# GpSimd masking of the attention probabilities: semaphore accounting per head pair, a small scratch operation, and constant setup

A Trainium2 kernel in raw Bass, reviewed for correctness before it was run.

## The reference

~~~python
import numpy as np
import jax
import jax.numpy as jnp
def _softmax(x, axis=-1):
    return jax.nn.softmax(x, axis=axis)
def _gelu(x):
    return jax.nn.gelu(x, approximate=True)
def _silu(x):
    return jax.nn.silu(x)
def _sigmoid(x):
    return jax.nn.sigmoid(x)
def _layernorm(x, axis=-1, eps=1e-05):
    m = jnp.mean(x, axis=axis, keepdims=True)
    v = jnp.var(x, axis=axis, keepdims=True)
    return (x - m) / jnp.sqrt(v + eps)
def _scatter_add(tgt, idx, src, axis=0):
    return tgt.at[idx].add(src)
def _segment_sum(src, seg, n):
    return jax.ops.segment_sum(src, seg, n)
kernel_name = 'mk_seq_postln_d1_jaxref_r4_29c227'
def setup_inputs(seed: int=0):
    np.random.seed(seed)
    _w = jnp.asarray
    def _L0_attn_setup():
        import jax, jax.numpy as jnp
        import numpy as np
        import math
        B, N, D, H = (1, 1024, 256, 16)
        HS = D // H
        NEG_INF = -10000.0
        key = jax.random.key(seed)
        k1, k2, k3, k4, k5 = jax.random.split(key, 5)
        return {'encodings': jax.random.normal(k1, (B, N, D), dtype=jnp.float32), 'attn_W': jax.random.normal(k2, (D, 3 * D), dtype=jnp.float32) * 0.02, 'attn_b': jax.random.normal(k3, (3 * D,), dtype=jnp.float32) * 0.02, 'out_W': jax.random.normal(k4, (D, D), dtype=jnp.float32) * 0.02, 'out_b': jax.random.normal(k5, (D,), dtype=jnp.float32) * 0.02}
    _L0_attn_in = _L0_attn_setup()
    def _L0_ffn_setup():
        import jax, jax.numpy as jnp
        import numpy as np
        B, N, D = (4, 1024, 256)
        E, K, H, ITERS = (8, 2, 64, 2)
        DT = 0.1
        C = 2 * D
        def _gelu(x):
            return jax.nn.gelu(x, approximate=False)
        def _inl(ctrl, xs, vs, mu):
            a, b, g = jnp.split(ctrl, 3, axis=-1)
            v_next = jax.nn.sigmoid(a) * vs - jax.nn.softplus(b) * (xs - mu)
            x_next = xs + DT * jax.nn.sigmoid(g) * v_next
            return (x_next, v_next)
        def _experts(ctx, idx, w1, b1, w2, b2):
            out = jnp.zeros((ctx.shape[0], w2.shape[2]), ctx.dtype)
            for e in range(E):
                h = _gelu(ctx @ w1[e] + b1[e])
                o = h @ w2[e] + b2[e]
                out = out + jnp.where((idx == e)[:, None], o, jnp.float32(0))
            return out
        def _forward(x, integration_weight, mu, router_w1, router_b1, router_w2, router_b2, halt_w1, halt_b1, halt_w2, halt_b2, expert_w1, expert_b1, expert_w2, expert_b2, shared_w1, shared_b1, shared_w2, shared_b2, shared_weight, refine_w1, refine_b1, refine_w2, refine_b2):
            b, n, d = x.shape
            xf = x.reshape(b * n, d)
            logits = _gelu(xf @ router_w1 + router_b1) @ router_w2 + router_b2
            probs = jax.nn.softmax(logits, axis=-1)
            topk_p, topk_i = jax.lax.top_k(probs, K)
            topk_p = topk_p / jnp.sum(topk_p, axis=-1, keepdims=True)
            flat_idx = topk_i.reshape(-1)
            flat_w = topk_p.reshape(-1, 1)
            v = jnp.zeros_like(xf)
            integrated = xf
            for _ in range(ITERS):
                ctx = jnp.concatenate([integrated, v], axis=-1)
                shared_ctrl = _gelu(ctx @ shared_w1 + shared_b1) @ shared_w2 + shared_b2
                x_sh, v_sh = _inl(shared_ctrl, integrated, v, mu)
                sw = jax.nn.sigmoid(shared_weight)
                ctx_e = jnp.repeat(ctx, K, axis=0)
                x_e = jnp.repeat(integrated, K, axis=0)
                v_e = jnp.repeat(v, K, axis=0)
                ctrl = _experts(ctx_e, flat_idx, expert_w1, expert_b1, expert_w2, expert_b2)
                x_r, v_r = _inl(ctrl, x_e, v_e, mu)
                x_r = (x_r * flat_w).reshape(-1, K, d).sum(axis=1)
                v_r = (v_r * flat_w).reshape(-1, K, d).sum(axis=1)
                x_next = sw * x_sh + (1.0 - sw) * x_r
                v_next = sw * v_sh + (1.0 - sw) * v_r
                halt = jax.nn.sigmoid(_gelu(integrated @ halt_w1 + halt_b1) @ halt_w2 + halt_b2)
                integrated = integrated + halt * (x_next - integrated)
                v = v + halt * (v_next - v)
            refined = _gelu(integrated @ refine_w1 + refine_b1) @ refine_w2 + refine_b2
            out = xf + integration_weight * refined
            return out.reshape(b, n, d)
        key = jax.random.key(seed)
        ks = jax.random.split(key, 12)
        rn = lambda k, s, sc=0.02: jax.random.normal(k, s, dtype=jnp.float32) * sc
        z = lambda s: jnp.zeros(s, jnp.float32)
        return {'x': jax.random.normal(ks[0], (B, N, D), dtype=jnp.float32), 'integration_weight': jnp.full((D,), 0.5, jnp.float32), 'mu': z((D,)), 'router_w1': rn(ks[1], (D, D // 4)), 'router_b1': z((D // 4,)), 'router_w2': rn(ks[2], (D // 4, E)), 'router_b2': z((E,)), 'halt_w1': rn(ks[3], (D, D // 4)), 'halt_b1': z((D // 4,)), 'halt_w2': rn(ks[4], (D // 4, 1)), 'halt_b2': z((1,)), 'expert_w1': rn(ks[5], (E, C, H)), 'expert_b1': z((E, H)), 'expert_w2': rn(ks[6], (E, H, 3 * D)), 'expert_b2': z((E, 3 * D)), 'shared_w1': rn(ks[7], (C, H)), 'shared_b1': z((H,)), 'shared_w2': rn(ks[8], (H, 3 * D)), 'shared_b2': z((3 * D,)), 'shared_weight': jnp.float32(0.5), 'refine_w1': rn(ks[9], (D, 2 * D)), 'refine_b1': z((2 * D,)), 'refine_w2': rn(ks[10], (2 * D, D)), 'refine_b2': z((D,))}
    _L0_ffn_in = _L0_ffn_setup()
    _d = {'L0_attn_encodings': _L0_attn_in['encodings'], 'L0_attn_attn_W': _L0_attn_in['attn_W'], 'L0_attn_attn_b': _L0_attn_in['attn_b'], 'L0_attn_out_W': _L0_attn_in['out_W'], 'L0_attn_out_b': _L0_attn_in['out_b'], 'L0_ffn_integration_weight': _L0_ffn_in['integration_weight'], 'L0_ffn_mu': _L0_ffn_in['mu'], 'L0_ffn_router_w1': _L0_ffn_in['router_w1'], 'L0_ffn_router_b1': _L0_ffn_in['router_b1'], 'L0_ffn_router_w2': _L0_ffn_in['router_w2'], 'L0_ffn_router_b2': _L0_ffn_in['router_b2'], 'L0_ffn_halt_w1': _L0_ffn_in['halt_w1'], 'L0_ffn_halt_b1': _L0_ffn_in['halt_b1'], 'L0_ffn_halt_w2': _L0_ffn_in['halt_w2'], 'L0_ffn_halt_b2': _L0_ffn_in['halt_b2'], 'L0_ffn_expert_w1': _L0_ffn_in['expert_w1'], 'L0_ffn_expert_b1': _L0_ffn_in['expert_b1'], 'L0_ffn_expert_w2': _L0_ffn_in['expert_w2'], 'L0_ffn_expert_b2': _L0_ffn_in['expert_b2'], 'L0_ffn_shared_w1': _L0_ffn_in['shared_w1'], 'L0_ffn_shared_b1': _L0_ffn_in['shared_b1'], 'L0_ffn_shared_w2': _L0_ffn_in['shared_w2'], 'L0_ffn_shared_b2': _L0_ffn_in['shared_b2'], 'L0_ffn_shared_weight': _L0_ffn_in['shared_weight'], 'L0_ffn_refine_w1': _L0_ffn_in['refine_w1'], 'L0_ffn_refine_b1': _L0_ffn_in['refine_b1'], 'L0_ffn_refine_w2': _L0_ffn_in['refine_w2'], 'L0_ffn_refine_b2': _L0_ffn_in['refine_b2']}
    _x0 = _d['L0_attn_encodings']
    _d['L0_attn_encodings'] = jax.random.normal(jax.random.fold_in(jax.random.key(seed), 1), (8, 512, 256), dtype=_x0.dtype)
    del _x0
    return _d
def reference(L0_attn_encodings, L0_attn_attn_W, L0_attn_attn_b, L0_attn_out_W, L0_attn_out_b, L0_ffn_integration_weight, L0_ffn_mu, L0_ffn_router_w1, L0_ffn_router_b1, L0_ffn_router_w2, L0_ffn_router_b2, L0_ffn_halt_w1, L0_ffn_halt_b1, L0_ffn_halt_w2, L0_ffn_halt_b2, L0_ffn_expert_w1, L0_ffn_expert_b1, L0_ffn_expert_w2, L0_ffn_expert_b2, L0_ffn_shared_w1, L0_ffn_shared_b1, L0_ffn_shared_w2, L0_ffn_shared_b2, L0_ffn_shared_weight, L0_ffn_refine_w1, L0_ffn_refine_b1, L0_ffn_refine_w2, L0_ffn_refine_b2):
    def _L0_attn_ref(encodings, attn_W, attn_b, out_W, out_b):
        import jax, jax.numpy as jnp
        import numpy as np
        import math
        B, N, D, H = (1, 1024, 256, 16)
        HS = D // H
        NEG_INF = -10000.0
        b, n, d = encodings.shape
        qkv = encodings @ attn_W + attn_b
        qkv = qkv.reshape(b, n, H, 3 * HS).transpose(0, 2, 1, 3)
        q, k, v = jnp.split(qkv, 3, axis=-1)
        scores = jnp.einsum('bhki,bhqi->bhkq', k, q) / math.sqrt(HS)
        mask = jnp.arange(n)[:, None] <= jnp.arange(n)[None, :]
        scores = jnp.where(mask, scores, jnp.float32(NEG_INF))
        prob = jax.nn.softmax(scores, axis=2)
        combined = jnp.einsum('bhkq,bhkl->bhql', prob, v)
        out = combined.transpose(0, 2, 1, 3).reshape(b, n, d)
        return out @ out_W + out_b
    def _L0_ffn_ref(x, integration_weight, mu, router_w1, router_b1, router_w2, router_b2, halt_w1, halt_b1, halt_w2, halt_b2, expert_w1, expert_b1, expert_w2, expert_b2, shared_w1, shared_b1, shared_w2, shared_b2, shared_weight, refine_w1, refine_b1, refine_w2, refine_b2):
        import jax, jax.numpy as jnp
        import numpy as np
        B, N, D = (4, 1024, 256)
        E, K, H, ITERS = (8, 2, 64, 2)
        DT = 0.1
        C = 2 * D
        def _gelu(x):
            return jax.nn.gelu(x, approximate=False)
        def _inl(ctrl, xs, vs, mu):
            a, b, g = jnp.split(ctrl, 3, axis=-1)
            v_next = jax.nn.sigmoid(a) * vs - jax.nn.softplus(b) * (xs - mu)
            x_next = xs + DT * jax.nn.sigmoid(g) * v_next
            return (x_next, v_next)
        def _experts(ctx, idx, w1, b1, w2, b2):
            out = jnp.zeros((ctx.shape[0], w2.shape[2]), ctx.dtype)
            for e in range(E):
                h = _gelu(ctx @ w1[e] + b1[e])
                o = h @ w2[e] + b2[e]
                out = out + jnp.where((idx == e)[:, None], o, jnp.float32(0))
            return out
        def _forward(x, integration_weight, mu, router_w1, router_b1, router_w2, router_b2, halt_w1, halt_b1, halt_w2, halt_b2, expert_w1, expert_b1, expert_w2, expert_b2, shared_w1, shared_b1, shared_w2, shared_b2, shared_weight, refine_w1, refine_b1, refine_w2, refine_b2):
            b, n, d = x.shape
            xf = x.reshape(b * n, d)
            logits = _gelu(xf @ router_w1 + router_b1) @ router_w2 + router_b2
            probs = jax.nn.softmax(logits, axis=-1)
            topk_p, topk_i = jax.lax.top_k(probs, K)
            topk_p = topk_p / jnp.sum(topk_p, axis=-1, keepdims=True)
            flat_idx = topk_i.reshape(-1)
            flat_w = topk_p.reshape(-1, 1)
            v = jnp.zeros_like(xf)
            integrated = xf
            for _ in range(ITERS):
                ctx = jnp.concatenate([integrated, v], axis=-1)
                shared_ctrl = _gelu(ctx @ shared_w1 + shared_b1) @ shared_w2 + shared_b2
                x_sh, v_sh = _inl(shared_ctrl, integrated, v, mu)
                sw = jax.nn.sigmoid(shared_weight)
                ctx_e = jnp.repeat(ctx, K, axis=0)
                x_e = jnp.repeat(integrated, K, axis=0)
                v_e = jnp.repeat(v, K, axis=0)
                ctrl = _experts(ctx_e, flat_idx, expert_w1, expert_b1, expert_w2, expert_b2)
                x_r, v_r = _inl(ctrl, x_e, v_e, mu)
                x_r = (x_r * flat_w).reshape(-1, K, d).sum(axis=1)
                v_r = (v_r * flat_w).reshape(-1, K, d).sum(axis=1)
                x_next = sw * x_sh + (1.0 - sw) * x_r
                v_next = sw * v_sh + (1.0 - sw) * v_r
                halt = jax.nn.sigmoid(_gelu(integrated @ halt_w1 + halt_b1) @ halt_w2 + halt_b2)
                integrated = integrated + halt * (x_next - integrated)
                v = v + halt * (v_next - v)
            refined = _gelu(integrated @ refine_w1 + refine_b1) @ refine_w2 + refine_b2
            out = xf + integration_weight * refined
            return out.reshape(b, n, d)
        return _forward(x, integration_weight, mu, router_w1, router_b1, router_w2, router_b2, halt_w1, halt_b1, halt_w2, halt_b2, expert_w1, expert_b1, expert_w2, expert_b2, shared_w1, shared_b1, shared_w2, shared_b2, shared_weight, refine_w1, refine_b1, refine_w2, refine_b2)
    x = L0_attn_encodings
    x = _layernorm(x + _L0_attn_ref(x, L0_attn_attn_W, L0_attn_attn_b, L0_attn_out_W, L0_attn_out_b), axis=-1)
    x = _layernorm(x + _L0_ffn_ref(x, L0_ffn_integration_weight, L0_ffn_mu, L0_ffn_router_w1, L0_ffn_router_b1, L0_ffn_router_w2, L0_ffn_router_b2, L0_ffn_halt_w1, L0_ffn_halt_b1, L0_ffn_halt_w2, L0_ffn_halt_b2, L0_ffn_expert_w1, L0_ffn_expert_b1, L0_ffn_expert_w2, L0_ffn_expert_b2, L0_ffn_shared_w1, L0_ffn_shared_b1, L0_ffn_shared_w2, L0_ffn_shared_b2, L0_ffn_shared_weight, L0_ffn_refine_w1, L0_ffn_refine_b1, L0_ffn_refine_w2, L0_ffn_refine_b2), axis=-1)
    return x
_drawn_inputs = setup_inputs
def setup_inputs(seed=0):
    import zlib
    import numpy as np
    out = dict(_drawn_inputs(seed))
    spreads = {'L0_ffn_integration_weight': (0.5, 0.6),
     'L0_ffn_mu': (0.0, 2.0),
     'L0_ffn_router_b1': (0.0, 2.0),
     'L0_ffn_router_b2': (0.0, 2.0),
     'L0_ffn_halt_b1': (0.0, 2.0),
     'L0_ffn_expert_b1': (0.0, 2.0),
     'L0_ffn_expert_b2': (0.0, 2.0),
     'L0_ffn_shared_b1': (0.0, 2.0),
     'L0_ffn_shared_b2': (0.0, 2.0),
     'L0_ffn_refine_b1': (0.0, 0.8),
     'L0_ffn_refine_b2': (0.0, 0.312)}
    factors = {'L0_attn_attn_W': 4.661,
     'L0_attn_attn_b': 8.0,
     'L0_attn_out_W': 4.148,
     'L0_attn_out_b': 2.901,
     'L0_ffn_router_w1': 55.968,
     'L0_ffn_router_w2': 41.442,
     'L0_ffn_halt_w1': 8.0,
     'L0_ffn_halt_w2': 8.0,
     'L0_ffn_expert_w1': 47.605,
     'L0_ffn_expert_w2': 40.157,
     'L0_ffn_shared_w1': 26.695,
     'L0_ffn_shared_w2': 23.083,
     'L0_ffn_refine_w1': 2.974,
     'L0_ffn_refine_w2': 2.76}
    for name, (base, spread) in spreads.items():
        noise = np.random.default_rng([zlib.crc32(name.encode()), seed]).standard_normal(out[name].shape)
        drawn = base * np.exp(spread * noise) if base else spread * noise
        out[name] = jnp.asarray(drawn.astype(out[name].dtype))
    for name, factor in factors.items():
        out[name] = (out[name] * factor).astype(out[name].dtype)
    return out
~~~

## The kernel before

This version passed the check below.

Parts that the change does not touch are left out, as marked.

~~~python
from contextlib import ExitStack
import concourse.bass as bass
from concourse import mybir
ALU = mybir.AluOpType
ACT = mybir.ActivationFunctionType
AX = mybir.AxisListType
F32 = mybir.dt.float32
BF16 = mybir.dt.bfloat16
F16 = mybir.dt.float16
U32 = mybir.dt.uint32
P = 128
SEQS = 8
TOK = 512
NT = TOK // P
D = 256
KC = D // P
HEADS = 16
HS = D // HEADS
HPC = P // HS
STACK = 6 * HS
QK_SCALE = 1.0 / 4.0
VW = 32
NEG = -1.0e30
EPS = 1e-5
Q_PARTS = (0, 0, 0, 1, 1, 2)
K_PARTS = (0, 1, 2, 0, 1, 0)
E = 8
HID = 64
EC = E * HID // P
FC = EC + 1
HCOLS = FC * P
CTRL = 3 * D
RH = 2 * D
RC = RH // P
DT = 0.1
STREAMS = 3
# ... lines 37 to 44 left out
NORM_STEPS = 6
def norm_buffers(sb, tag):
    shapes = {"stats": [P, NT, 6], "mv": [P, NT, 2], "var": [P, NT], "log": [P, NT], "rstd": [P, NT], "tmp": [P, NT]}
    return {name: sb(f"{tag}_{name}", shape, F32) for name, shape in shapes.items()}
def variance(dve, nc, step, steps, res, n, var_ready):
    v = nc.vector
    for t in range(NT):
        last = v.bn_stats(n["stats"][:, t, :], res[:, t, :])
    last.then_inc(step, 1)
    dve.wait_ge(step, steps.next())
    v.memset(n["tmp"][:], 0.0)
    for t in range(NT):
        last = v.bn_aggr(n["mv"][:, t, :], n["stats"][:, t, :])
    last.then_inc(step, 1)
    dve.wait_ge(step, steps.next())
    v.tensor_scalar(n["var"][:], n["mv"][:, :, 1], EPS, None, ALU.add).then_inc(var_ready, 1)
def reciprocal_root(dve, nc, step, steps, n, rstd_raw, rnd):
    v, y, tmp = nc.vector, n["rstd"][:], n["tmp"][:]
    dve.wait_ge(rstd_raw, rnd + 1)
    v.tensor_tensor(tmp, y, y, ALU.mult).then_inc(step, 1)
    dve.wait_ge(step, steps.next())
    v.tensor_tensor(tmp, tmp, n["var"][:], ALU.mult).then_inc(step, 1)
    dve.wait_ge(step, steps.next())
    v.tensor_scalar(tmp, tmp, -0.5, 1.5, ALU.mult, ALU.add).then_inc(step, 1)
    dve.wait_ge(step, steps.next())
    v.tensor_tensor(y, y, tmp, ALU.mult).then_inc(step, 1)
    dve.wait_ge(step, steps.next())
    steps.end()
def rsqrt_guess(act, nc, n, sems, rnd):
    var_ready, rstd_step, rstd_raw = sems
    act.wait_ge(var_ready, rnd + 1)
    nc.scalar.activation(n["log"][:], n["var"][:], ACT.Ln).then_inc(rstd_step, 1)
    act.wait_ge(rstd_step, rnd + 1)
    nc.scalar.activation(n["rstd"][:], n["log"][:], ACT.Exp, scale=-0.5).then_inc(rstd_raw, 1)
def normalised(nc, out, res, n):
    for t in range(NT):
        last = nc.vector.tensor_scalar(out[:, t, :], res[:, t, :], n["mv"][:, t, 0:1], n["rstd"][:, t:t + 1],
                                       ALU.subtract, ALU.mult)
    return last
def attention(nc, encodings, attn_W, attn_b, out_W, out_b, parts_dram, normed_dram):
    with ExitStack() as ctx:
        def sb(name, shape, dt):
            return ctx.enter_context(nc.sbuf_tensor(name, shape, dt))
        primed = []
        def sem(name, start=0):
            s = ctx.enter_context(nc.semaphore(name))
            if start:
                primed.append((s, start))
            return s
        ps = ctx.enter_context(nc.psum_tensor("att_ps", [P, 8, 512], F32))
        MAIN, MAXIMA, OUTPUTS, TURNED = 4, 4, 6, 7
        wqk = sb("wqk", [P, KC, 2, D], F32)
        wv = sb("wv", [P, KC, D], F32)
        wo = sb("wo", [P, KC, D], F32)
        bias_row = sb("bias_row", [1, 2, D], F32)
        bias_qk = sb("bias_qk", [P, 4], F32)
        bias_v = sb("bias_v", [P, D], F32)
        bias_o = sb("bias_o", [P, D], F32)
        one = sb("one", [1, 2], F32)
        ident = sb("ident", [P, P], F32)
        identb = sb("identb", [P, P], BF16)
        mask_q = sb("mask_q", [P, P], BF16)
        x_in = [sb(f"x_in{p}", [P, NT, D], F32) for p in range(2)]
        xo = [sb(f"xo{p}", [P, NT, D], F32) for p in range(2)]
        xT = sb("xT", [P, KC, TOK], F32)
        qk32 = sb("qk32", [P, 4, TOK], F32)
        parts = sb("parts", [P, 3, 4, TOK], BF16)
        q_stack = [sb(f"q_stack{p}", [STACK + 2, HEADS, TOK], BF16) for p in range(2)]
        k_stack = [sb(f"k_stack{p}", [STACK + 2, HEADS, TOK], BF16) for p in range(2)]
        values = [sb(f"values{p}", [P, NT, HEADS, VW], F32) for p in range(2)]
        probs = sb("probs", [P, 4, 5, TOK], F32)
        neg_max = sb("neg_max", [P, 2 * HEADS, NT], F32)
        max_parts = sb("max_parts", [HEADS * NT, 2, P], BF16)
        heads_out = sb("heads_out", [P, TOK], F32)
        rden = sb("rden", [P, NT, 4], F32)
        attn = sb("attn", [P, NT, D], F32)
        attnT = sb("attnT", [P, KC, TOK], F32)
        res = sb("res", [P, NT, D], F32)
        norm = norm_buffers(sb, "att")
        normed = sb("normed", [P, NT, D], F32)
        weights_in = sem("weights_in")
        const_step = sem("const_step")
        consts = sem("consts")
        bias_ps = sem("bias_ps")
        bias_ok = sem("bias_ok")
        x_full = [sem(f"x_full{p}") for p in range(2)]
        x_added = sem("x_added")
        main_filled = [sem(f"main_filled{i}") for i in range(MAIN)]
        main_freed = [sem(f"main_freed{i}", 1) for i in range(MAIN)]
        max_filled = [sem(f"max_filled{i}") for i in range(2)]
        max_freed = [sem(f"max_freed{i}", 1) for i in range(2)]
        split_step = sem("split_step")
        parts_ready = sem("parts_ready", 1)
        parts_stored = sem("parts_stored", 1)
        stack_full = [[sem(f"stack_full{p}{m}") for m in range(2)] for p in range(2)]
        outputs_filled = sem("outputs_filled")
        turned_filled = sem("turned_filled")
        max_step = sem("max_step")
        max_ready = sem("max_ready", 1)
        max_rows_full = [sem(f"max_rows_full{p}") for p in range(2)]
        probs_masked = sem("probs_masked")
        heads_ready = sem("heads_ready", 1)
        attn_step = sem("attn_step")
        attn_ready = sem("attn_ready", 1)
        res_ready = sem("res_ready")
        norm_step = sem("norm_step")
        norm_sems = (sem("var_ready"), sem("rstd_step"), sem("rstd_raw"))
        normed_ready = sem("normed_ready")
        normed_stored = sem("normed_stored", 1)
        PAIRS = HEADS // 2
        BLOCKS = 5
        MAX_USES = PAIRS * BLOCKS // 2
        MAX_AT = ((0, 1), (2,), (3,), (4,), (5,), (6,), (7,), ())
        WEIGHT_LOADS = KC * 3 + 5
        FRONT = ["x0", "x1", "q0", "q1", "k0", "k1", "v0", "v1"]
        TAIL = ["a0", "a1", "o0", "o1"]
        def fills(tail, front):
            names = []
            for j in range(PAIRS):
                names += [f"e{j}{u}" for u in range(BLOCKS)]
                if tail and j in (1, 2):
                    names += TAIL[2 * j - 2:2 * j]
                if front and j in (2, 3, 4):
                    names += FRONT[2 * j - 4:2 * j - 2]
            return names + (FRONT[6:] if front else [])
        class Step:
            def __init__(self, b, half, p, uses, names):
                self.b, self.half, self.p, self.uses, self.names = b, half, p, uses, names
                self.tail, self.front = "a0" in names and "e00" in names, "x0" in names
            def spot(self, name):
                n = self.names.index(name)
                return n % MAIN, self.uses + n // MAIN
        FIRST = 2 * len(FRONT) // MAIN
        SECOND = FIRST + len(fills(False, True)) // MAIN
        FULL = len(fills(True, True)) // MAIN
        STEP_6 = SECOND + 5 * FULL
        STEP_7 = STEP_6 + len(fills(True, False)) // MAIN
        STEP_8 = STEP_7 + len(fills(True, False)) // MAIN
        def sequences(eng, front, maxima, step, tail):
            for b in range(2):
                front(Step(b - 2, -1, b, b * len(FRONT) // MAIN, FRONT))
            maxima(0, 0, 0)
            step(Step(0, 0, 0, FIRST, fills(False, True)), True)
            with eng.Fori(0, 2) as i:
                step(Step(2 * i + 1, i, 1, 2 * FULL * i + SECOND, fills(True, True)), True)
                step(Step(2 * i + 2, i + 1, 0, 2 * FULL * i + SECOND + FULL, fills(True, True)), True)
            step(Step(5, 2, 1, SECOND + 4 * FULL, fills(True, True)), True)
            step(Step(6, 3, 0, STEP_6, fills(True, False)), True)
            step(Step(7, 3, 1, STEP_7, fills(True, False)), False)
            tail(Step(8, 4, 0, STEP_8, TAIL))
        block = ctx.enter_context(nc.Block())
        x_dram = encodings.rearrange("s (t p) d -> s p t d", p=P)
        normed_out = normed_dram.rearrange("s (t p) d -> s p t d", p=P)
        @block.sync
        def _(sp):
            for s, start in primed:
                sp.sem_inc(s, start)
# ... lines 202 to 220 left out
                    for part in range(3):
                        sp.dma_start(parts_dram[s, half, part].rearrange("m f n -> f m n"),
                                     parts[:, part, 2 * half:2 * half + 2, :]).then_inc(parts_stored, 16)
                sp.wait_ge(parts_stored, 96 * (s + 1) + 1)
            def load_stacks(s, p, m):
                heads = slice(m * HEADS // 2, (m + 1) * HEADS // 2)
                for half, stack, rows in ((0, q_stack[p], Q_PARTS), (1, k_stack[p], K_PARTS)):
                    for j, part in enumerate(rows):
                        sp.dma_start(stack[j * HS:(j + 1) * HS, heads, :],
                                     parts_dram[s, half, part, m].rearrange("(h i) n -> i h n", i=HS)
                                     ).then_inc(stack_full[p][m], 16)
            def front(st):
                store_parts(st.b + 2)
                for m in range(2):
                    load_stacks(st.b + 2, st.p, m)
            def maxima(s, p, nth):
                sp.wait_ge(max_ready, s + 1 + 1)
                for part in range(2):
                    sp.dma_start(q_stack[p][STACK + part:STACK + part + 1, :, :],
                                 max_parts[:, part, :]).then_inc(max_rows_full[p], 16)
            def load_x(s, p):
                sp.wait_ge(x_added, s - 1)
                sp.dma_start(x_in[p][:], x_dram[s]).then_inc(x_full[p], 16)
            def tail(st):
                sp.wait_ge(normed_ready, st.b)
                sp.dma_start(normed_out[st.b - 1], normed[:]).then_inc(normed_stored, 16)
            def step(st, more):
                b, p = st.b, st.p
                if isinstance(b, int) and b == 0:
                    load_x(2, 0)
                if st.tail:
                    tail(st)
                if st.front and not (isinstance(b, int) and b == 5):
                    load_x(b + 3, 1 - p)
                if st.front:
                    store_parts(b + 2)
                    load_stacks(b + 2, p, 0)
                if more:
                    maxima(b + 1, 1 - p, 0)
                if st.front:
                    bank, use = st.spot("e74")
                    sp.wait_ge(main_filled[bank], use + 1)
                    load_stacks(b + 2, p, 1)
            sequences(sp, front, maxima, step, tail)
            sp.wait_ge(normed_stored, 16 * SEQS + 1)
        @block.gpsimd
        def _(pool):
            steps = Steps(0, 0)
            g = nc.gpsimd
            g.memset(ident[:], 1.0).then_inc(const_step, 1)
            pool.wait_ge(const_step, steps.next())
            g.affine_select(out=ident[:], in_=ident[:], compare_op=ALU.is_equal, fill=0.0,
                            base=0, pattern=[[-1, P]], channel_multiplier=1).then_inc(const_step, 1)
            pool.wait_ge(const_step, steps.next())
            g.tensor_copy(identb[:], ident[:]).then_inc(const_step, 1)
            pool.wait_ge(const_step, steps.next())
            for mask, step in ((mask_q, 1),):
                g.memset(mask[:], 0.0).then_inc(const_step, 1)
                pool.wait_ge(const_step, steps.next())
                g.affine_select(out=mask[:], in_=mask[:], compare_op=ALU.is_ge, fill=NEG,
                                base=0, pattern=[[-step, P]], channel_multiplier=step).then_inc(const_step, 1)
                pool.wait_ge(const_step, steps.next())
            g.memset(neg_max[:, HEADS:, :], 0.0).then_inc(const_step, 1)
            pool.wait_ge(const_step, steps.next())
            g.memset(one[:], 1.0).then_inc(consts, 1)
            pool.wait_ge(consts, 1)
            for p in range(2):
                g.memset(values[p][:], 0.0).then_inc(const_step, 1)
                pool.wait_ge(const_step, steps.next())
                g.memset(values[p][:, :, :, HS:HS + 1], 1.0).then_inc(const_step, 1)
                pool.wait_ge(const_step, steps.next())
            g.memset(k_stack[0][STACK:STACK + 2, :, :], 1.0).then_inc(const_step, 1)
            pool.wait_ge(const_step, steps.next())
            g.memset(k_stack[1][STACK:STACK + 2, :, :], 1.0).then_inc(consts, 1)
            pool.wait_ge(consts, 2)
            pool.wait_ge(weights_in, 16 * WEIGHT_LOADS)
            def residual(b, p, nth):
                pool.wait_ge(x_full[p], 16 * (nth + 1))
                if not (isinstance(b, int) and b < 2):
                    pool.wait_ge(res_ready, b - 1)
                g.tensor_tensor(xo[p][:], x_in[p][:], bias_o[:].unsqueeze(1).to_broadcast([P, NT, D]),
                                ALU.add).then_inc(x_added, 1)
            def mask_probs(st, pair):
                for u in range(BLOCKS):
                    bank, use = st.spot(f"e{pair}{u}")
                    pool.wait_ge(main_freed[bank], use + 1 + 1)
                buffer = probs[:, pair % 4]
                for blocks in (buffer[:, :, 0:P], buffer[:, 1:5:3, 3 * P:], buffer[:, 2:3, 2 * P:3 * P]):
                    g.affine_select(out=blocks, in_=blocks, compare_op=ALU.is_ge, fill=0.0, base=0,
                                    pattern=[[0, blocks.shape[1]], [1, P]],
                                    channel_multiplier=-1).then_inc(probs_masked, 1)
            def step(st, more):
                for pair in range(PAIRS):
                    mask_probs(st, pair)
                    if st.tail and more and pair == 3:
                        residual(st.b + 1, 1 - st.p, st.half + st.p)
            residual(0, 0, 0)
            residual(1, 1, 0)
            sequences(pool, lambda st: None, lambda s, p, nth: None, step, lambda st: None)
        @block.scalar
        def _(act):
            nc.scalar.preload_act_table_set("natural_log_exp_and_others")
            act.wait_ge(bias_ps, 1)
            nc.scalar.mul(bias_qk[:, 0:2], ps[:, OUTPUTS, 0:2], QK_SCALE)
            nc.scalar.copy(bias_qk[:, 2:4], ps[:, OUTPUTS, 2:4]).then_inc(bias_ok, 1)
            act.wait_ge(bias_ok, 1)
            def filled(st, name):
                bank, use = st.spot(name)
                act.wait_ge(main_filled[bank], use + 1)
                return ps[:, bank, :], main_freed[bank]
            def turn_x(st):
                src, free = filled(st, "x0")
                nc.scalar.copy(xT[:, 0, :], src).then_inc(free, 1)
            def project(st, kind):
                s = st.b + 2
                if kind == "q":
                    act.wait_ge(parts_ready, 2 * s + 1)
                    act.wait_ge(parts_stored, 96 * s + 1)
                scale = QK_SCALE if kind == "q" else 1.0
                for c in range(KC):
                    m = c + (0 if kind == "q" else KC)
                    src, free = filled(st, f"{kind}{c}")
                    nc.scalar.activation(qk32[:, m, :], src, ACT.Identity, bias=bias_qk[:, m:m + 1], scale=scale)
                    nc.scalar.activation(parts[:, 0, m, :], src, ACT.Identity, bias=bias_qk[:, m:m + 1],
                                         scale=scale).then_inc(free, 1)
            def front(st):
                turn_x(st)
                project(st, "q")
                project(st, "k")
            def maxima(s, p, nth):
                pass
            def heads(b, g):
                act.wait_ge(outputs_filled, 4 * b + g + 1)
                nc.scalar.copy(heads_out[:], ps[:, OUTPUTS, :]).then_inc(heads_ready, 1)
            def turn_attn(st):
                src, free = filled(st, "a0")
                nc.scalar.copy(attnT[:, 0, :], src).then_inc(free, 1)
            def tail(st):
                heads(st.b - 1, 3)
                turn_attn(st)
                rsqrt_guess(act, nc, norm, norm_sems, st.b - 1)
            def step(st, more):
                b = st.b
                for pair in range(PAIRS):
                    if pair in (4, 6):
                        heads(b, pair // 2 - 2)
# ... lines 367 to 384 left out
        def _(dve):
# ... lines 386 to 406 left out
            def take_values(st):
                if isinstance(st.b, int) and st.b == -2:
                    dve.wait_ge(consts, 2)
                for c in range(2):
                    src, free = filled(st, f"v{c}")
                    for t in range(2):
                        last = v.tensor_tensor(
                            values[st.p][:, 2 * c + t, :, 0:HS],
                            src[:, t * D:(t + 1) * D].rearrange("p (h d) -> p h d", d=HS),
                            bias_v[:].rearrange("p (h d) -> p h d", d=HS), ALU.add)
                    last.then_inc(free, 1)
            def front(st):
# ... lines 419 to 444 left out
            def maxima(s, p, nth):
                for pair in range(PAIRS):
                    pair_maxima(s, pair)
                split_maxima(s)
# ... lines 449 to 459 left out
            def residual(st):
                dve.wait_ge(x_added, st.b)
                for u in range(2):
                    src, free = filled(st, f"o{u}")
                    v.tensor_tensor(res[:, 2 * u:2 * u + 2, :], src.rearrange("p (t d) -> p t d", d=D),
                                    xo[1 - st.p][:, 2 * u:2 * u + 2, :], ALU.add).then_inc(free, 1)
                for u in range(2):
                    bank, use = st.spot(f"o{u}")
# ... lines 468 to 480 left out
            def step(st, more):
                b = st.b
                for pair in range(PAIRS):
                    if more:
                        for m in MAX_AT[pair]:
# ... lines 486 to 512 left out
        def _(pe):
# ... lines 514 to 544 left out
                                         xT[:, c, :], start=(c == 0), stop=(c == KC - 1))
                    last.then_inc(done, 1)
            def project_rows(st, name, src, w):
                for u in range(2):
                    dst, done = ring(st, f"{name}{u}")
                    for t in range(2):
                        tok = slice((2 * u + t) * P, (2 * u + t + 1) * P)
                        for c in range(KC):
                            last = t_.matmul(dst[:, t * D:(t + 1) * D], src[:, c, tok], w[:, c, :],
                                             start=(c == 0), stop=(c == KC - 1))
                    last.then_inc(done, 1)
            def front(st):
                turn_x(st)
                project(st, "q")
                project(st, "k")
                project_rows(st, "v", xT, wv)
            def scores(out, stationary, moving, mask, at):
                t_.matmul(out, stationary, moving, start=True, stop=False)
                return t_.matmul(out[:, at:at + P], identb[:], mask, start=False, stop=True)
            def by_query(p, h, i, out):
                return scores(out, q_stack[p][0:STACK, h, i * P:(i + 1) * P], k_stack[p][0:STACK, h, 0:(i + 1) * P],
                              mask_q[:], i * P)
            def by_key(p, h, i, out):
                return t_.matmul(out, k_stack[p][:, h, i * P:(i + 1) * P], q_stack[p][:, h, i * P:TOK],
                                 start=True, stop=True)
            def fill(kind, p, pair, u, bank, blocks):
                four, one_and_three, two = blocks
                h = 2 * pair + u // 3
                if u in (0, 3):
                    return kind(p, h, four, bank)
                if u in (1, 4):
                    for i, cols in one_and_three:
                        last = kind(p, h, i, bank[:, cols])
                    return last
                kind(p, 2 * pair, two, bank[:, 0:2 * P])
                return kind(p, 2 * pair + 1, two, bank[:, 2 * P:])
            def pair_maxima(s, p, nth, pair):
                if pair in (0, PAIRS // 2):
                    pe.wait_ge(stack_full[p][pair // (PAIRS // 2)], 16 * 12 * (nth + 1))
                for u in range(BLOCKS):
                    k = BLOCKS * pair + u
                    pe.wait_ge(max_freed[k % 2], MAX_USES * s + k // 2 + 1)
                    fill(by_query, p, pair, u, ps[:, MAXIMA + k % 2, :],
                         (3, ((0, slice(0, P)), (2, slice(P, 4 * P))), 1)).then_inc(max_filled[k % 2], 1)
            def turn_maxima(s):
                for k in range(2):
                    pe.wait_ge(max_freed[k], MAX_USES * (s + 1) + 1)
                if not (isinstance(s, int) and s == 0):
                    pe.wait_ge(attn_ready, 4 * (s - 1) + 2 + 1)
                t_.transpose(ps[:, TURNED, 0:P], neg_max[:].rearrange("p h t -> p (h t)"),
                             ident[:]).then_inc(turned_filled, 1)
            def maxima(s, p, nth):
                for pair in range(PAIRS):
                    pair_maxima(s, p, nth, pair)
                turn_maxima(s)
            def outputs(st, g, blocks):
                pe.wait_ge(probs_masked, 3 * (PAIRS * st.b + 2 * g + 2))
                if 0 in blocks:
                    pe.wait_ge(heads_ready, 4 * st.b + g + 1)
                for i in blocks:
                    for j in range(4):
                        h, slot = 4 * g + j, (2 * g + j // 2) % 4
                        u0 = 3 * (j % 2)
                        src = {0: (u0, slice(0, TOK)), 1: (u0 + 1, slice(0, 3 * P)),
                               2: (2, slice((j % 2) * 2 * P, (j % 2 + 1) * 2 * P)),
                               3: (u0 + 1, slice(3 * P, TOK))}[i]
                        last = t_.matmul(ps[VW * j:VW * (j + 1), OUTPUTS, i * P:TOK], values[st.p][:, i, h, :],
                                         probs[:, slot, src[0], src[1]], start=(i == 0), stop=(i == NT - 1))
                return last
            def turn_heads(b, g, after_maxima):
                pe.wait_ge(heads_ready, 4 * b + g + 1 + 1)
                if after_maxima:
                    pe.wait_ge(max_ready, b + 2 + 1)
                else:
                    pe.wait_ge(attn_ready, 4 * b + g + 1)
                for t in range(NT):
                    last = t_.transpose(ps[:, TURNED, t * P:(t + 1) * P], heads_out[:, t * P:(t + 1) * P], ident[:])
                last.then_inc(turned_filled, 1)
            def turn_attn(st):
                pe.wait_ge(attn_ready, 4 * st.b + 1)
                turn(st, "a", attn)
            def project_out(st):
                freed(st, "a0")
                freed(st, "a1")
                project_rows(st, "o", attnT, wo)
            def tail(st):
                turn_heads(st.b - 1, 3, False)
                turn_attn(st)
                project_out(st)
            def step(st, more):
                b, p = st.b, st.p
                pe.wait_ge(max_rows_full[p], 32 * (st.half + 1))
                for pair in range(PAIRS):
                    for u in range(BLOCKS):
                        dst, done = ring(st, f"e{pair}{u}")
                        fill(by_key, p, pair, u, dst,
                             (0, ((1, slice(0, 3 * P)), (3, slice(3 * P, TOK))), 2)).then_inc(done, 1)
                    if more:
                        for m in MAX_AT[pair]:
                            pair_maxima(b + 1, 1 - p, st.half + p, m)
                    if st.tail and pair == 0:
                        turn_heads(b - 1, 3, False)
                    if st.tail and pair == 1:
                        turn_attn(st)
                    if st.tail and pair == 2:
                        project_out(st)
                    if st.front and pair == 2:
                        turn_x(st)
                    if st.front and pair == 3:
                        project(st, "q")
                    if st.front and pair == 4:
                        project(st, "k")
                    if pair in (3, 5, 7):
# ... lines 658 to 668 left out
def experts(nc, w, normed_dram, out):
    with ExitStack() as ctx:
        def sb(name, shape, dt):
            return ctx.enter_context(nc.sbuf_tensor(name, shape, dt))
        primed = []
        def sem(name, start=0):
            s = ctx.enter_context(nc.semaphore(name))
# ... lines 676 to 678 left out
        UPDATE_STEPS = {1: 3, 2: 5, 3: 0}
        DVE_STEPS = {1: 6 + EC, 2: 3 + EC, 3: 0}
        GROUPS, PAIR = SEQS, 2
        ps = ctx.enter_context(nc.psum_tensor("exp_ps", [P, 8, 512], F32))
# ... lines 683 to 788 left out
        FIRST = [(1, 0), (1, 1)]
        ROUND = [(2, 0), (2, 1), (3, 0), (1, 0), (3, 1), (1, 1)]
        LAST = [(2, 0), (2, 1), (3, 0), (3, 1)]
        ROUNDS = GROUPS // PAIR - 1
        FILLS = {1: ["x0", "x1", "rh", "h4", "logits", "h0", "onehot", "h1", "mask00", "mask10", "mask01", "mask11",
# ... lines 794 to 839 left out
        DVE_MASKS = (0,)
        def hs(it):
            return FC if it < 3 else RC
        SMALL = 2 + 1 + 2 + 4 + 4 + 1
# ... lines 844 to 928 left out
        def _(pool):
# ... lines 930 to 934 left out
            pool.wait_ge(const_step, steps.next())
            gp_.affine_select(out=ident[:], in_=ident[:], compare_op=ALU.is_equal, fill=0.0,
                              base=0, pattern=[[-1, P]], channel_multiplier=1).then_inc(const_step, 1)
            pool.wait_ge(const_step, steps.next())
            gp_.tensor_copy(identb[:], ident[:]).then_inc(const_step, 1)
# ... lines 940 to 943 left out
            pool.wait_ge(const_step, steps.next())
            gp_.affine_select(out=spread[:], in_=spread[:], compare_op=ALU.is_equal, fill=0.0, base=0,
                              pattern=[[-2, EC], [-1, 2], [0, HID]], channel_multiplier=1).then_inc(const_step, 1)
            pool.wait_ge(const_step, steps.next())
            for e in range(E):
# ... lines 949 to 969 left out
            def keep_x1(st):
                bank, use = st.spot("x1")
                pool.wait_ge(ring_filled[bank], use + 1)
                gp_.tensor_tensor(x2[st.g][:], x1[st.g][:], x1[st.g][:], ALU.add).then_inc(x1_kept, 1)
            def residual(st):
                n = st.kinds(3)
# ... lines 976 to 980 left out
                pool.wait_ge(x1_kept, n + 1)
                gp_.tensor_tensor(res[:], res[:], x2[st.g][:], ALU.add).then_inc(res_ready, 1)
            def stage(st):
                n, g, last, nxt = st.controls, st.g, st.last_stage, st.next_stage
# ... lines 985 to 1011 left out
        def _(act):
# ... lines 1013 to 1060 left out
            def stage(st):
# ... lines 1062 to 1075 left out
                for c in range(1, EC if it < 3 else RC):
                    gelu(st, c)
                    if it == 1:
                        for m in ((0, 1) if c == 1 else (c,)):
                            for k in range(1 if m in DVE_MASKS else 2):
                                src, free = filled(st, f"mask{k}{m}")
                                nc.scalar.copy(masks[g][:, k, m, :], src).then_inc(free, 1)
                if nxt and it == 3 and nxt.it < 3:
# ... lines 1084 to 1105 left out
        def _(dve):
# ... lines 1107 to 1126 left out
            dve.wait_ge(gate_ready, 1)
            v.tensor_scalar(gate[:, 0:1], gate_t[:], 0.5, 0.5, ALU.mult, ALU.add)
            v.tensor_scalar(gate[:, 1:2], gate_t[:], -0.5, 0.5, ALU.mult, ALU.add).then_inc(setup_step, 1)
            dve.wait_ge(setup_step, setup.next())
            def filled(st, what):
# ... lines 1132 to 1146 left out
            def route(st, chain):
                it, g, n = st.it, st.g, st.controls
                src, free = filled(st, "logits")
                v.tensor_tensor(logits[:], src[:, 0:NT * 16].rearrange("p (t c) -> p t c", t=NT)[:, :, 0:E + 1],
                                b2rh[:].unsqueeze(1).to_broadcast([P, NT, E + 1]), ALU.add).then_inc(free, 1)
                freed(st, "logits")
                if it == 1:
# ... lines 1154 to 1172 left out
            def stream_weights(st, chain):
                it, g, n = st.it, st.g, st.controls
                dve.wait_ge(gates_done, n + 1)
                if it == 1:
                    v.tensor_scalar(weights[g][:, :, 1], gates_t[:, :, 0], 0.5, 0.5, ALU.mult, ALU.add)
                    v.tensor_scalar(weights[g][:, :, 2], gates_t[:, :, 0], -0.5, 0.5, ALU.mult,
                                    ALU.add).then_inc(dve_step, 1)
                    dve.wait_ge(dve_step, chain.next())
                    v.tensor_scalar(weights[g][:, :, 1:3], weights[g][:, :, 1:3], gate[:, 1:2], None, ALU.mult)
                    v.tensor_copy(weights[g][:, :, 0], gate[:, 0:1].to_broadcast([P, NT]))
                v.tensor_scalar(halt[:], gates_t[:, :, 1], -0.5, -0.5, ALU.mult, ALU.add).then_inc(dve_step, 1)
                dve.wait_ge(dve_step, chain.next())
                v.tensor_tensor(nw[g][:], weights[g][:], halt[:].unsqueeze(2).to_broadcast([P, NT, STREAMS]),
# ... lines 1186 to 1222 left out
            def update(st, t):
# ... lines 1224 to 1227 left out
                if it == 2:
                    v.scalar_tensor_tensor(a, a, 1.0, vh[g][:, t, :].unsqueeze(1).to_broadcast(
                 [P, STREAMS, D]), ALU.add, ALU.mult).then_inc(update_step, 1)
                    dve.wait_ge(update_step, steps.next())
                    v.tensor_tensor(sp[:, t], sp[:, t], a, ALU.subtract).then_inc(update_step, 1)
                    dve.wait_ge(update_step, steps.next())
                v.scalar_tensor_tensor(gg, gg, 1.0, sp[:, t], ALU.add, ALU.mult).then_inc(update_step, 1)
                dve.wait_ge(update_step, steps.next())
                src = x1 if it == 1 else x2
                x_new, v_new = x2[g][:, t, :], vh[g][:, t, :]
                for s in range(STREAMS):
                    if it == 1:
                        if s == 0:
                            v.tensor_scalar(v_new, sp[:, t, s, :], nw[g][:, t, s:s + 1], None, ALU.mult)
                        else:
                            v.scalar_tensor_tensor(v_new, sp[:, t, s, :], nw[g][:, t, s:s + 1], v_new,
                                                   ALU.mult, ALU.add)
                    last = v.scalar_tensor_tensor(x_new, ctrl[:, t, s, 2 * D:], nwx[g][:, t, s:s + 1],
                                                  src[g][:, t, :] if s == 0 else x_new, ALU.mult, ALU.add)
                    if s < 2:
                        last.then_inc(update_step, 1)
# ... lines 1249 to 1259 left out
            def take_refined(st):
                for u in range(2):
                    s = slice(2 * u, 2 * u + 2)
                    dve.wait_ge(ctrl_filled[u], st.slot_uses(u) + 1)
                    v.tensor_tensor(res[:, s, :], ctrl_ps(u)[:, 0:2 * D].rearrange("p (t d) -> p t d", d=D),
                                    rf_b2[:].unsqueeze(1).to_broadcast([P, 2, D]), ALU.add).then_inc(ctrl_freed[u], 1)
            def refine_variance(st):
                n = st.kinds(3)
# ... lines 1268 to 1322 left out
        def _(pe):
# ... lines 1324 to 1359 left out
            def chunk(st, c, moving):
                dst, done = ring(st, f"h{c}")
                cols = slice(c * P, (c + 1) * P)
                split_products(dst, [((w1[:, 0, j, cols], w1[:, 1, j, cols]), m)
                                     for j, m in enumerate(moving)]).then_inc(done, 1)
            def mask(st, k, c):
                dst, done = ring(st, f"mask{k}{c}")
                t_.matmul(dst, spread[:, c, :], onehotT[st.g][:, k, :], start=True, stop=True).then_inc(done, 1)
            def hidden(st):
# ... lines 1369 to 1391 left out
                if it == 1:
                    for c in range(2):
                        mask(st, 0, c)
                        mask(st, 1, c)
                for c in range(2, EC):
                    chunk(st, c, moving)
                    if it == 1:
                        mask(st, 0, c)
                        mask(st, 1, c)
            def control(st, t):
                it, g, h0 = st.it, st.g, st.before(hs)
# ... lines 1403 to 1478 left out
def build(nc, args, out):
    a = dict(zip([n.replace("L0_", "") for n in _INS], args))
    parts_dram = nc.dram_tensor("parts_dram", [SEQS, 2, 3, 2, P, TOK], BF16).ap()
    normed_dram = nc.dram_tensor("normed_dram", [SEQS, TOK, D], F32).ap()
# ... lines 1483 to 1485 left out
_INS = ['L0_attn_encodings', 'L0_attn_attn_W', 'L0_attn_attn_b', 'L0_attn_out_W', 'L0_attn_out_b',
# ... lines 1487 to 1491 left out
def kernel(**inputs):
# ... lines 1493 to 1498 left out
    for name in _INS:
# ... lines 1500 to 1503 left out
        args.append(nc.dram_tensor(f"in_{name}", a.shape, _mybir.dt.from_np(a.dtype), kind="ExternalInput").ap())
    out = nc.dram_tensor("out_0", (SEQS, TOK, D), F32, kind="ExternalOutput").ap()
# ... lines 1506 to 1509 left out
~~~

## The change

Each head pair's causal masking on GpSimd becomes a closed group in the `probs_masked` count. The engine first waits until the previous pair's group has completed, then takes the five `main_freed` waits, issues a tiny add on a scratch tile, and issues the three in-place selects. All four operations increment the semaphore, which starts at one, and TensorE's wait is rescaled to four per pair plus one. The one-entry loop that builds `mask_q` is also written out straight.

~~~diff
--- before.py
+++ after.py
@@ -100,8 +100,9 @@
         bias_qk = sb("bias_qk", [P, 4], F32)
         bias_v = sb("bias_v", [P, D], F32)
         bias_o = sb("bias_o", [P, D], F32)
         one = sb("one", [1, 2], F32)
+        unused = sb("unused", [P, 2], F32)
         ident = sb("ident", [P, P], F32)
         identb = sb("identb", [P, P], BF16)
         mask_q = sb("mask_q", [P, P], BF16)
         x_in = [sb(f"x_in{p}", [P, NT, D], F32) for p in range(2)]
@@ -141,9 +142,9 @@
         turned_filled = sem("turned_filled")
         max_step = sem("max_step")
         max_ready = sem("max_ready", 1)
         max_rows_full = [sem(f"max_rows_full{p}") for p in range(2)]
-        probs_masked = sem("probs_masked")
+        probs_masked = sem("probs_masked", 1)
         heads_ready = sem("heads_ready", 1)
         attn_step = sem("attn_step")
         attn_ready = sem("attn_ready", 1)
         res_ready = sem("res_ready")
@@ -273,15 +274,16 @@
                             base=0, pattern=[[-1, P]], channel_multiplier=1).then_inc(const_step, 1)
             pool.wait_ge(const_step, steps.next())
             g.tensor_copy(identb[:], ident[:]).then_inc(const_step, 1)
             pool.wait_ge(const_step, steps.next())
-            for mask, step in ((mask_q, 1),):
-                g.memset(mask[:], 0.0).then_inc(const_step, 1)
-                pool.wait_ge(const_step, steps.next())
-                g.affine_select(out=mask[:], in_=mask[:], compare_op=ALU.is_ge, fill=NEG,
-                                base=0, pattern=[[-step, P]], channel_multiplier=step).then_inc(const_step, 1)
-                pool.wait_ge(const_step, steps.next())
+            g.memset(mask_q[:], 0.0).then_inc(const_step, 1)
+            pool.wait_ge(const_step, steps.next())
+            g.affine_select(out=mask_q[:], in_=mask_q[:], compare_op=ALU.is_ge, fill=NEG,
+                            base=0, pattern=[[-1, P]], channel_multiplier=1).then_inc(const_step, 1)
+            pool.wait_ge(const_step, steps.next())
             g.memset(neg_max[:, HEADS:, :], 0.0).then_inc(const_step, 1)
+            pool.wait_ge(const_step, steps.next())
+            g.memset(unused[:], 0.0).then_inc(const_step, 1)
             pool.wait_ge(const_step, steps.next())
             g.memset(one[:], 1.0).then_inc(consts, 1)
             pool.wait_ge(consts, 1)
             for p in range(2):
@@ -300,11 +302,13 @@
                     pool.wait_ge(res_ready, b - 1)
                 g.tensor_tensor(xo[p][:], x_in[p][:], bias_o[:].unsqueeze(1).to_broadcast([P, NT, D]),
                                 ALU.add).then_inc(x_added, 1)
             def mask_probs(st, pair):
+                pool.wait_ge(probs_masked, 4 * (PAIRS * st.b + pair) + 1)
                 for u in range(BLOCKS):
                     bank, use = st.spot(f"e{pair}{u}")
                     pool.wait_ge(main_freed[bank], use + 1 + 1)
+                g.tensor_tensor(unused[:, 0:1], unused[:, 1:2], unused[:, 1:2], ALU.add).then_inc(probs_masked, 1)
                 buffer = probs[:, pair % 4]
                 for blocks in (buffer[:, :, 0:P], buffer[:, 1:5:3, 3 * P:], buffer[:, 2:3, 2 * P:3 * P]):
                     g.affine_select(out=blocks, in_=blocks, compare_op=ALU.is_ge, fill=0.0, base=0,
                                     pattern=[[0, blocks.shape[1]], [1, P]],
@@ -597,9 +601,9 @@
                 for pair in range(PAIRS):
                     pair_maxima(s, p, nth, pair)
                 turn_maxima(s)
             def outputs(st, g, blocks):
-                pe.wait_ge(probs_masked, 3 * (PAIRS * st.b + 2 * g + 2))
+                pe.wait_ge(probs_masked, 4 * (PAIRS * st.b + 2 * g + 2) + 1)
                 if 0 in blocks:
                     pe.wait_ge(heads_ready, 4 * st.b + g + 1)
                 for i in blocks:
                     for j in range(4):
~~~

## The check

The check is the build for the chip, then a run in the instruction-level simulator with its race detector on. The run must end, and the outputs must be finite and agree with the reference within bounds. The ways it can end:

A. it passes
B. a data race: two accesses to the same memory (SBUF, PSUM or DRAM) that nothing orders, a PSUM bank conflict among them
C. a semaphore race: a wait that different increments can meet, or an increment or clear that is not ordered with a wait and can change what the wait sees
D. deadlock or hang: instructions wait on each other for ever, whether the build finds the cycle, the simulator stops, or the run times out
E. NaN or inf turns up in an output or on the way
F. wrong values: finite, but they differ from the reference by more than the check allows
G. a read of memory that was never written or still holds another tile's data, or an access out of bounds
H. the build refuses the kernel: no space, an operand or instruction that the hardware rules do not allow, or a check of the builder such as low-precision accumulation
I. the chip stops the program with an error

## The review, before the run

**`probs_masked` arithmetic, the main risk.** The semaphore now starts at 1, added on the sync queue by `sp.sem_inc(s, start)`. Each `mask_probs` call adds four: one from the scratch `tensor_tensor` and three from the `affine_select` loop. After n pairs the value is 4n+1.

GpSimd waits for `4 * (PAIRS * st.b + pair) + 1`. That is 1 for the very first pair, 5 for the second, and 33 at the start of sequence 1.

TensorE waits for `4 * (PAIRS * st.b + 2 * g + 2) + 1`. At b=0, g=0 this is 9, which is 1+4·2, so pairs 0 and 1 are complete. At b=7, g=3 it is 257, exactly the total 1+4·64. Neither the scale nor the offset is off by one.

**Loop trips.** `sequences` visits b=0, then 1, 2, 3, 4 through `Fori(0, 2)`, then 5, 6, 7. GpSimd's `step` runs all eight pairs in each, so `PAIRS * st.b + pair` is the true running index. The symbolic form is the one TensorE already used. Values up to 257 are no novelty, since `parts_stored` reaches 769.

**Semaphore race.** GpSimd cannot issue pair n's increments before 4n+1 is reached. TensorE's value of 9 can therefore be met only by the start value and the eight operations of pairs 0 and 1. The first wait, for 1, can be met only by the sync queue's increment. This is tighter than before, when within a sequence nothing held one pair's selects behind the previous pair's. A start value added by the sync queue is the same pattern as `main_freed` and `heads_ready`.

**Deadlock.** The new wait looks only at earlier GpSimd instructions and the start value, which depends on nothing. It adds no edge to another engine. The first pair's wait for 1 would hang if the semaphore were not primed, but `sem("probs_masked", 1)` puts it in the list.

**Scratch tile.** `memset(unused[:], 0.0)` covers both columns, and `pool.wait_ge(const_step, steps.next())` follows before anything reads it. The add reads column 1 and writes column 0, so its operands do not overlap. The next pair's write to column 0 is behind the 4n+1 wait, which includes the previous add. No other engine in the code shown touches the tile.

**`probs` buffers.** The five `main_freed` waits still precede all three selects. The three blocks are disjoint: columns 0 to P of all rows, the last P columns of rows 1 and 4, and columns 2P to 3P of row 2. They also do not touch `unused`. ScalarE's reuse of slot `pair % 4` is guarded through `outputs_filled`, taken for example by `heads(b, pair // 2 - 2)`. That chain still passes through TensorE's wait on completed masking.

**Constants.** Writing out the `mask_q` loop keeps pattern `[[-1, P]]` and multiplier 1. `const_step` gains one increment and one wait, in step. `consts` keeps its two increments, so its waiters see the same counts.

**Space and operands.** By the declared shapes the attention tensors take about 197,000 bytes per partition. The Trainium skill page "SBUF — State Buffer" leaves about 208 KiB usable on trn2, so 8 more bytes fit, padding included. A float32 `[P, 1]` add on GpSimd with SBUF operands in one partition range is legal. The same builder call already appears in `residual`.

**Numerics.** Nothing that reaches the output changes. The scratch result is never read.

**Least trust.** The sections not shown could hold another wait on `probs_masked` with the old factor of three. The code shown needs none: ScalarE and VectorE take results from `outputs_filled` and later semaphores, and TensorE's `outputs` is the natural consumer. A stale wait would be weak and would show as a race on `probs`.

Chances: A 92%, B 2%, C 2%, D 1.5%, E 0.3%, F 0.7%, G 0.5%, H 0.8%, I 0.2%.

Forecast: A.

## The result

The version passed the check.

## An earlier try

An earlier version of this change failed with a data race:

~~~text
RaceCondition: Single-core race (core 0)
WRITE(unused) without proper synchronization with prior op WRITE(unused) which is Pool instruction #22, but this WRITE is only synchronized with Pool instructions through #19.
Prior Instruction I-517 :  PL TensorTensor wait:S[main_freed0]>=7 out=[dt.float32@unused_set:[[2, 128], [1, 1]]] in=[dt.float32@unused_set+1:[[2, 128], [1, 1]], dt.float32@unused_set+1:[[2, 128], [1, 1]]] op=AluOpType.add 
Current Instruction I-526 :  PL TensorTensor wait:S[main_freed1]>=8 out=[dt.float32@unused_set:[[2, 128], [1, 1]]] in=[dt.float32@unused_set+1:[[2, 128], [1, 1]], dt.float32@unused_set+1:[[2, 128], [1, 1]]] op=AluOpType.add 
~~~

From that version to this one:

~~~diff
--- before.py
+++ after.py
@@ -137,19 +137,19 @@
         split_step = sem("split_step")
         parts_ready = sem("parts_ready", 1)
         parts_stored = sem("parts_stored", 1)
         stack_full = [[sem(f"stack_full{p}{m}") for m in range(2)] for p in range(2)]
         outputs_filled = sem("outputs_filled")
         turned_filled = sem("turned_filled")
         max_step = sem("max_step")
         max_ready = sem("max_ready", 1)
         max_rows_full = [sem(f"max_rows_full{p}") for p in range(2)]
-        probs_masked = sem("probs_masked")
+        probs_masked = sem("probs_masked", 1)
         heads_ready = sem("heads_ready", 1)
         attn_step = sem("attn_step")
         attn_ready = sem("attn_ready", 1)
         res_ready = sem("res_ready")
         norm_step = sem("norm_step")
         norm_sems = (sem("var_ready"), sem("rstd_step"), sem("rstd_raw"))
         normed_ready = sem("normed_ready")
         normed_stored = sem("normed_stored", 1)
         PAIRS = HEADS // 2
@@ -297,22 +297,23 @@
             pool.wait_ge(consts, 2)
             pool.wait_ge(weights_in, 16 * WEIGHT_LOADS)
             def residual(b, p, nth):
                 pool.wait_ge(x_full[p], 16 * (nth + 1))
                 if not (isinstance(b, int) and b < 2):
                     pool.wait_ge(res_ready, b - 1)
                 g.tensor_tensor(xo[p][:], x_in[p][:], bias_o[:].unsqueeze(1).to_broadcast([P, NT, D]),
                                 ALU.add).then_inc(x_added, 1)
             def mask_probs(st, pair):
+                pool.wait_ge(probs_masked, 4 * (PAIRS * st.b + pair) + 1)
                 for u in range(BLOCKS):
                     bank, use = st.spot(f"e{pair}{u}")
                     pool.wait_ge(main_freed[bank], use + 1 + 1)
-                g.tensor_tensor(unused[:, 0:1], unused[:, 1:2], unused[:, 1:2], ALU.add)
+                g.tensor_tensor(unused[:, 0:1], unused[:, 1:2], unused[:, 1:2], ALU.add).then_inc(probs_masked, 1)
                 buffer = probs[:, pair % 4]
                 for blocks in (buffer[:, :, 0:P], buffer[:, 1:5:3, 3 * P:], buffer[:, 2:3, 2 * P:3 * P]):
                     g.affine_select(out=blocks, in_=blocks, compare_op=ALU.is_ge, fill=0.0, base=0,
                                     pattern=[[0, blocks.shape[1]], [1, P]],
                                     channel_multiplier=-1).then_inc(probs_masked, 1)
             def step(st, more):
                 for pair in range(PAIRS):
                     mask_probs(st, pair)
                     if st.tail and more and pair == 3:
@@ -595,19 +596,19 @@
                 if not (isinstance(s, int) and s == 0):
                     pe.wait_ge(attn_ready, 4 * (s - 1) + 2 + 1)
                 t_.transpose(ps[:, TURNED, 0:P], neg_max[:].rearrange("p h t -> p (h t)"),
                              ident[:]).then_inc(turned_filled, 1)
             def maxima(s, p, nth):
                 for pair in range(PAIRS):
                     pair_maxima(s, p, nth, pair)
                 turn_maxima(s)
             def outputs(st, g, blocks):
-                pe.wait_ge(probs_masked, 3 * (PAIRS * st.b + 2 * g + 2))
+                pe.wait_ge(probs_masked, 4 * (PAIRS * st.b + 2 * g + 2) + 1)
                 if 0 in blocks:
                     pe.wait_ge(heads_ready, 4 * st.b + g + 1)
                 for i in blocks:
                     for j in range(4):
                         h, slot = 4 * g + j, (2 * g + j // 2) % 4
                         u0 = 3 * (j % 2)
                         src = {0: (u0, slice(0, TOK)), 1: (u0 + 1, slice(0, 3 * P)),
                                2: (2, slice((j % 2) * 2 * P, (j % 2 + 1) * 2 * P)),
                                3: (u0 + 1, slice(3 * P, TOK))}[i]
~~~

## Which parts matter

Each of these was run through the same check:

- the change without its part at lines 145 to 145 (from `probs_masked = sem("probs_masked")`) of the kernel before: deadlocked ("DeadlockException: Deadlock detected! / simulate(): machine quiescent with 26 timeline(s) still parked — deadlock: /   core 0 I-1261: parked on SemWait { wait: SyncWait { sync_type: semaphore, id: 127, ant_name: Some("outputs_filled"), wait_mode: sem_ge_imm, wait_value: Some(1), wait_reg: None }, receive_overhead_ns: 8 }")
- the change without its part at lines 277 to 284 (from `for mask, step in ((mask_q, 1),):`) of the kernel before: read memory that it had not written, or went out of bounds ("RuntimeError: Attempt to read data for sbuf tensor unused (id: 14) accessed memory that's uninitialized")
- the change without its part at lines 601 to 601 (from `pe.wait_ge(probs_masked, 3 * (PAIRS * st.b + 2 * g + 2))`) of the kernel before: failed with a data race ("RaceCondition: Single-core race (core 0) / READ(probs) without proper synchronization with prior op WRITE(probs) which is Pool instruction #27, but this READ is only synchronized with Pool instructions through #26. / Prior Instruction I-530 :  PL TensorScalarAffineSelect out=[dt.float32@probs_set+2560:[[10240, 128], [512, 5], [1, 128]]] in=[R[Pool_zero], dt.float32@probs_set+2560:[[10240, 128], [512, 5], [1, 128]]] base=0 pattern=[[0, 5], [1, 128]] channel_multiplier=-1 compare_op=AluOpType.is_ge fill_value=nan  update:S[probs_masked]++1")

## Why

**The scratch tile.** `unused[:, 0:1]` is written by `g.tensor_tensor(unused[:, 0:1], unused[:, 1:2], unused[:, 1:2], ALU.add)` once per head pair, so two successive pairs write the same bytes. The earlier try issued this add with no increment and no wait on the previous pair's operations, and the detector stopped it with a WRITE against a WRITE on `unused`.

Its two instructions can be placed. In sequence 0, `uses` is FIRST = 2·8/4 = 4.
- `e04` is fill 4: bank 0, use 5, wait 7. That is I-517's `main_freed0` wait, so I-517 is pair 0's add.
- `e14` is fill 9: bank 1, use 6, wait 8. That is I-526's `main_freed1` wait, so I-526 is pair 1's add.

The message says pair 0's add is Pool #22 and that synchronisation reaches only #19. Counting back in issue order, #21 and #20 are the two `residual` adds and #19 is the `k_stack[1]` memset. That memset is covered by `pool.wait_ge(consts, 2)`, the last wait there on one of GpSimd's own increments. Program order on the engine did not count. In the code shown `main_freed` is raised, apart from its start value, by ScalarE and VectorE, and neither had by then waited for the previous add or for the selects issued after it.

Now the add carries `.then_inc(probs_masked, 1)`, and the next pair opens with `pool.wait_ge(probs_masked, 4 * (PAIRS * st.b + pair) + 1)`. For pair 1 that is 5: the start value, the add and three selects. The previous add is inside the count.

**The start value.** In `mask_probs`, GpSimd's wait stands before the add and selects that supply every non-start increment. For the first pair it asks for 1, so only `sem("probs_masked", 1)` can satisfy it. With that line left out the run deadlocked. The timeline named is parked on `outputs_filled` for 1, the value that ScalarE's `heads(0, 0)` waits for. By the code, GpSimd stops first at its wait for 1. TensorE's `outputs` then waits for 9 that never comes, and ScalarE waits behind TensorE. The other 25 timelines are not printed.

**TensorE's wait.** The wait is now `4 * (PAIRS * st.b + 2 * g + 2) + 1`, which is 9 for the first group: 1 plus four operations each for pairs 0 and 1. With the old line kept, the wait was 3·2 = 6. Start value 1, pair 0's #22 to #25 and pair 1's add #26 make 6. The run reported exactly that: a READ of `probs` synchronised through #26, while the select #27 was not covered. That select's offset 2560 is 5·512, slot 1, so it is pair 1's first select.

Dropping only the `+ 1` would give 8, met after seven operations, with pair 1's last select uncovered (not run).

**Initialisation.** The add reads column 1. `g.memset(unused[:], 0.0)` writes both columns, and a `const_step` wait follows. Without that part the run stopped on an uninitialised read of `unused`. The part also holds the written-out `mask_q` code, which keeps the old pattern and multiplier. The error names only `unused`.

**The loop.** GpSimd runs eight pairs in every sequence, so `PAIRS * st.b + pair` is a running index through `Fori(0, 2)`. The last TensorE wait is 257 = 1 + 4·64, and the run ended.

**Not settled.** No run separates the new GpSimd wait from the add's increment: the earlier try lacked both. Nothing shown reads the scratch add's result.

## On a chip

No chip run is shown. By the Trainium skill's GPSIMD Engine Reference, consecutive Pool instructions are no barrier between Q7 cores and a wait on the completion semaphore is the remedy, which is the form the new wait has. Whether the earlier try's overlap would have hurt on silicon is not shown; by the same page each core would write column 0 only on its own partitions.

## The review in hindsight

The forecast of A was right. The deciding step was to write out the semaphore as 4n+1 after n pairs and test both waits against it: "At b=0, g=0 this is 9, which is 1+4·2, so pairs 0 and 1 are complete." It also checked the scratch tile against its own previous write: "The next pair's write to column 0 is behind the 4n+1 wait, which includes the previous add." That is the pair of accesses on which the earlier try failed.

Three of its side remarks are borne out by the runs with a part left out. It said the first pair's wait would hang without the start value, and that run deadlocked. It said a stale wait with the factor of three "would show as a race on `probs`", and keeping the old TensorE line did so. It noted that the memset and its wait come before the first read, and leaving the memset out gave an uninitialised read.

No real flaw stands out. The place it trusted least, a possible further wait on `probs_masked` in lines left out, turned out to cause no failure in the check.

## What to carry to other kernels

When an operation is added to a counted group, recount every wait on that semaphore: increments from the new operation and a new start value can satisfy an old threshold while a real producer is still outstanding, as they did for the value 6 here. A GpSimd scratch output that nobody reads still needs initialised inputs, and an order between its successive writes even on that one engine. When a wait is placed before the only operations that raise its semaphore, check that a start value lets the first trip through.
